# A change to a kernel

A Trainium2 kernel in raw Bass. Each change is traced through the code before it is run; then its result is given, and at the end why.

## The inputs

From the reference program:

~~~python
kernel_name = 'mk_adaln_attn_ffn_d2_seqx_r8_6e4ce1'
~~~

The reference program's inputs, by name, type and shape:

~~~text
x: float32 [8, 256, 128]
cond_1024: float32 [8, 128]
L0_cond_WQ_w: float32 [128, 1024]
L0_cond_WQ_b: float32 [1024]
L0_cond_WK_w: float32 [128, 1024]
L0_cond_WK_b: float32 [1024]
L0_cond_WV_w: float32 [128, 1024]
L0_cond_WV_b: float32 [1024]
L0_cond_WO_w: float32 [1024, 128]
L0_cond_WO_b: float32 [128]
L0_attn_Wqkv: float32 [128, 3072]
L0_attn_Wout: float32 [1024, 128]
L0_attn_bout: float32 [128]
L0_cond2_W_ir: float32 [128, 128]
L0_cond2_W_iz: float32 [128, 128]
L0_cond2_W_in: float32 [128, 128]
L0_cond2_b_ir: float32 [128]
L0_cond2_b_iz: float32 [128]
L0_cond2_b_in: float32 [128]
L0_cond2_W_hr: float32 [128, 128]
L0_cond2_W_hz: float32 [128, 128]
L0_cond2_W_hn: float32 [128, 128]
L0_cond2_b_hn: float32 [128]
L0_ffn_router_w: float32 [8, 128]
L0_ffn_W1: float32 [8, 128, 512]
L0_ffn_b1: float32 [8, 512]
L0_ffn_W2: float32 [8, 512, 128]
L0_ffn_b2: float32 [8, 128]
L1_cond_W: float32 [128, 256]
L1_cond_b: float32 [128]
L1_cond_alpha: float32 [128]
L1_attn_w_q12: float32 [128, 256]
L1_attn_w_k12: float32 [128, 256]
L1_attn_w_v: float32 [128, 128]
L1_attn_lambda_q1: float32 [128]
L1_attn_lambda_k1: float32 [128]
L1_attn_lambda_q2: float32 [128]
L1_attn_lambda_k2: float32 [128]
L1_cond2_weight: float32 [128, 128]
L1_ffn_gate_w: float32 [8, 128]
L1_ffn_wg: float32 [8, 512, 128]
L1_ffn_wu: float32 [8, 512, 128]
L1_ffn_wd: float32 [8, 128, 512]
~~~

## The kernel

This version passes the check below. Parts that the changes do not touch are left out, as marked.

~~~python
from contextlib import ExitStack
import concourse.bass as bass
from concourse import mybir
F32 = mybir.dt.float32
BF16 = mybir.dt.bfloat16
I32 = mybir.dt.int32
ACT = mybir.ActivationFunctionType
ALU = mybir.AluOpType
AX = mybir.AxisListType
P = 128
B, T, D = 8, 256, 128
TOK = B * T
NBLK = TOK // P
HEADS, HD = 16, 64
INNER = HEADS * HD
NC = INNER // P
E = 8
# ... lines 18 to 23 stand in the diff
                      ("lq1", 1), ("lk1", 1), ("lq2", 1), ("lk2", 1), ("b1", E * NF), ("cond", B),
                      ("router", E), ("gate", E), ("b2_0", 1)):
    ROWS[_name] = (_at, _count)
    _at += _count
NROWS = _at
class Net:
    pass
def allocate(nc, ctx):
    n = Net()
    def sb(name, shape, dt=F32):
        return ctx.enter_context(nc.sbuf_tensor(name, shape, dt))
    n.sb = sb
    n.xT = sb("xT", [P, TOK])
    n.cols = sb("cols", [P, P])
# ... lines 38 to 44 stand in the diff
    n.wq12 = sb("wq12", [P, 2 * D])
# ... lines 46 to 52 stand in the diff
    n.load_x = ctx.enter_context(nc.semaphore("load_x"))
    n.load_local = ctx.enter_context(nc.semaphore("load_local"))
    n.load_later = ctx.enter_context(nc.semaphore("load_later"))
# ... lines 56 to 62 stand in the diff
             ("bo", a["L0_cond_WO_b"]), ("bout", a["L0_attn_bout"]),
             ("alpha", a["L1_cond_alpha"]), ("lq1", a["L1_attn_lambda_q1"]), ("lk1", a["L1_attn_lambda_k1"]),
             ("lq2", a["L1_attn_lambda_q2"]), ("lk2", a["L1_attn_lambda_k2"])]
    with ExitStack() as local:
        def sem(name):
            return local.enter_context(nc.semaphore(name))
        rows_done = sem("rows_done"); ident_base = sem("ident_base"); ident_done = sem("ident_done")
        x_turned = sem("x_turned"); x_kept = sem("x_kept")
        rows = local.enter_context(nc.sbuf_tensor("rows", [NROWS, P], F32))
# ... lines 72 to 74 left out
        with nc.Block() as block:
            @block.sync
            def _(sp):
                for name, src in small:
                    r0, k = ROWS[name]
                    sp.dma_start(rows[r0:r0 + k, :], src.rearrange("(r d) -> r d", d=P)).then_inc(n.load_small, 16)
                r0, k = ROWS["b1"]
                sp.dma_start(rows[r0:r0 + k, :], a["L0_ffn_b1"].rearrange("e (c f) -> (e c) f", f=P)).then_inc(n.load_small, 16)
                for name, src in (("cond", "cond_1024"), ("router", "L0_ffn_router_w"), ("gate", "L1_ffn_gate_w")):
                    r0, k = ROWS[name]
                    sp.dma_start(rows[r0:r0 + k, :], a[src]).then_inc(n.load_small, 16)
                r0 = ROWS["b2_0"][0]
                sp.dma_start(rows[r0:r0 + 1, :], a["L0_ffn_b2"][0:1, :]).then_inc(n.load_small, 16)
            @block.scalar
            def _(act):
                act.dma_start(xtok[:, :, :], a["x"].rearrange("b (i p) d -> p (b i) d", p=P)).then_inc(n.load_x, 16)
                for dst, key in ((wk, "L0_cond_WK_w"), (wv, "L0_cond_WV_w"), (wq, "L0_cond_WQ_w")):
                    act.dma_start(dst[:, :], a[key]).then_inc(n.load_local, 16)
# ... lines 93 to 98 left out
                nc.scalar.activation(n.cols[:, 0:NROWS], turn_rows[:, :], ACT.Copy)
            @block.gpsimd
            def _(pool):
                pool.memset(n.ident[:, :], 0.0).then_inc(ident_base, 1)
                pool.wait_ge(ident_base, 1)
                pool.affine_select(out=n.ident[:, :], in_=n.ident[:, :], compare_op=ALU.not_equal, fill=1.0,
                                   base=0, pattern=[[-1, P]], channel_multiplier=1).then_inc(ident_done, 1)
                pool.wait_ge(ident_done, 1)
                pool.tensor_copy(n.identb[:, :], n.ident[:, :])
# ... lines 108 to 113 stand in the diff
                pe.wait_ge(ident_done, 1)
                pe.wait_ge(n.load_x, 16)
                for g in range(NBLK // 4):
                    if g >= 2:
                        pe.wait_ge(x_kept, g - 1)
                    for i in range(4):
                        mm = nc.tensor.transpose(turn[g % 2][:, i, :], xtok[:, 4 * g + i, :], n.ident[:, :])
                    mm.then_inc(x_turned, 1)
                pe.wait_ge(n.load_small, 16 * (len(small) + 5))
                nc.tensor.transpose(turn_rows[:, :], rows[:, :], n.ident[0:NROWS, 0:NROWS]).then_inc(rows_done, 1)
def local_attention(nc, n, a, yB, wq, wk, wv, wo, wqkv, wout):
    J = 3
    GB = 2
    W = GB * T
    NG = B // GB
    STEPS = NG * NC
# ... lines 130 to 133 left out
    SCALE = float(HD) ** -0.5
    with ExitStack() as local:
        def sb(name, shape, dt=F32):
            return local.enter_context(nc.sbuf_tensor(name, shape, dt))
        def ps(name, shape, dt=F32):
            return local.enter_context(nc.psum_tensor(name, shape, dt))
        def sem(name):
            return local.enter_context(nc.semaphore(name))
# ... lines 142 to 165 left out
        pj = [ps(f"pj{i}", [P, W]) for i in range(2)]
        bc = [ps(f"bc{i}", [P, W]) for i in range(2)]
        sc = ps("sc", [P, W])
        y_ps = ps("y_ps", [P, W])
        tok = ps("tok", [P, W])
        tr = ps("tr", [2 * 3 * HR, 2, W], BF16)
# ... lines 172 to 183 left out
        with nc.Block() as block:
            @block.sync
            def _(sp):
                sp.dma_start(wqkv[:, :], a["L0_attn_Wqkv"]).then_inc(n.load_linear, 16)
                sp.dma_start(wout[:, :, :], a["L0_attn_Wout"].rearrange("(c p) d -> p c d", p=P)).then_inc(n.load_linear, 16)
                for i, key in enumerate(("L0_cond2_W_ir", "L0_cond2_W_iz", "L0_cond2_W_in",
# ... lines 190 to 199 stand in the diff
                pool.memset(pick[:, :, :, :, :], 0.0).then_inc(const_a, 1)
                done = 1
                for j in range(J):
                    for part in range(3):
                        pool.wait_ge(const_a, done)
                        pool.affine_select(out=pick[:, j, :, :, :], in_=pick[:, j, :, :, :], compare_op=ALU.not_equal,
                                           fill=1.0, base=-HR * part - 3 * HR * (j % 2), pattern=[[-2, NC], [-1, 2], [0, HD]],
                                           channel_multiplier=1).then_inc(const_a, 1)
                        done += 1
            @block.tensor
            def _(pe):
# ... lines 211 to 216 left out
                def project(s, i):
                    if s >= STEPS:
                        return
                    g, c = divmod(s, NC)
# ... lines 221 to 439 left out
            def _(dve):
# ... lines 441 to 465 left out
                def product(s):
# ... lines 467 to 472 left out
                    three = bass.AP(one.tensor, one.offset, [one.ap[0], (1, J), *one.ap[1:]])
# ... lines 474 to 513 left out
                rows = prob[:, :, :, :].rearrange("p i j e -> p (i j) e")
# ... lines 515 to 523 left out
                def part_last(g):
                    dve.wait_ge(soft, 9 * g + 8)
                    nc.vector.tensor_tensor(rest2[:, :, :], rest1[:, :, :], parts[:, :, 1, :], ALU.subtract).then_inc(soft, 1)
# ... lines 527 to 580 left out
def linear_attention(nc, n, yB, wqkv, wout):
    SEG = T // P
# ... lines 583 to 585 left out
    W = P + 2
    GROUPS = ((0, 1, 2), (3, 4, 5), (6, 7))
    NG = len(GROUPS)
    with ExitStack() as local:
        def sb(name, shape, dt=F32):
            return local.enter_context(nc.sbuf_tensor(name, shape, dt))
        def ps(name, shape):
            return local.enter_context(nc.psum_tensor(name, shape, F32))
        def sem(name):
            return local.enter_context(nc.semaphore(name))
        kk = [sb(f"kk{i}", [P, SEG, INNER]) for i in range(2)]
        vv = [sb(f"vv{i}", [P, SEG, NC, W]) for i in range(2)]
# ... lines 598 to 603 left out
        heads = sb("l_heads", [P, SEG, INNER])
        headsT = sb("l_headsT", [P, NC, T])
        mask = sb("mask", [P, W])
        pj = [ps(f"lpj{i}", [P, 512]) for i in range(2)]
        kv_ps = [ps(f"kv_ps{i}", [P, 3, W]) for i in range(2)]
        att_ps = [ps(f"att_ps{i}", [P, 3, W]) for i in range(2)]
        t_ps = ps("lt_ps", [P, 4, P])
        out_ps = ps("out_ps", [P, T])
# ... lines 612 to 615 left out
        def kind(i):
            if i >= ELU:
                return "v", i - ELU
            return ("k", "q")[i // 2 % 2], 2 * (i // 4) + i % 2
        def elu_target(b, i):
            what, j = kind(i)
# ... lines 622 to 628 stand in the diff
                def project(b, i):
                    if b >= B:
                        return
                    g = PIECES * b + i
                    if g >= 2:
# ... lines 634 to 646 left out
                def key_values(b, j):
# ... lines 648 to 650 left out
                    for k, c in enumerate(GROUPS[j]):
                        for i in range(SEG):
                            mm = nc.tensor.matmul(kv_ps[g % 2][:, k, :], kk[b % 2][:, i, P * c:P * c + P],
                                                  vv[b % 2][:, i, c, :], start=(i == 0), stop=(i == SEG - 1))
                    mm.then_inc(kv_done, 1)
                def attend(b, j):
                    i, grp = divmod(j, NG)
                    g = 2 * NG * b + j
                    pe.wait_ge(kv_kept, NG * b + grp + 1)
# ... lines 660 to 665 left out
                def turn(b, j):
                    i, half = divmod(j, 2)
                    pe.wait_ge(normed, 2 * NG * b + NG * i + (2, 3)[half])
# ... lines 669 to 708 left out
            def _(act):
                act.wait_ge(const, 1)
                def keep(b, i):
# ... lines 712 to 731 left out
                def keep_turned(b, j):
                    i, half = divmod(j, 2)
# ... lines 734 to 754 left out
            def _(dve):
# ... lines 756 to 774 left out
                def keep_key_values(b, j):
# ... lines 776 to 780 left out
                    nc.vector.tensor_tensor(kv[:, c:c + k, :], kv_ps[g % 2][:, 0:k, :],
                                            mask[:, :].unsqueeze(1).broadcast_to([P, k, W]), ALU.mult).then_inc(kv_kept, 1)
                def normalise(b, j):
                    i, grp = divmod(j, NG)
# ... lines 785 to 814 left out
def gru_scan(nc, n, a, hist, w1, w2, diffT, logits):
    G = P // B
    GROUPS = T // G
    JOBS = GROUPS * E
    SEG = T // P
    FILL = 16
    b10, b20, r0 = ROWS["b1"][0], ROWS["b2_0"][0], ROWS["router"][0]
    with ExitStack() as local:
        def sb(name, shape, dt=F32):
            return local.enter_context(nc.sbuf_tensor(name, shape, dt))
        def sem(name):
            return local.enter_context(nc.semaphore(name))
        def ps(name, shape):
            return local.enter_context(nc.psum_tensor(name, shape, F32))
# ... lines 829 to 848 stand in the diff
        choice_kept = sem("g_choice_kept"); bias_in = sem("g_bias_in"); bias_kept = sem("g_bias_kept"); back_in = sem("g_back_in"); kept = sem("g_kept")
        def gate_slot(pre, s):
            return pre[s // G % 2][:, B * (s % G):B * (s % G) + B]
        def n_slot(s):
            return pre_n[s // G % 2][:, 16 * (s % G):16 * (s % G) + 16]
        def second(ap):
            return ap.rearrange("p (b two) -> p two b", two=2)[:, 1]
        def first(ap):
            return ap.rearrange("p (b two) -> p two b", two=2)[:, 0]
        def at_step(s):
# ... lines 859 to 867 stand in the diff
                sp.dma_start(w1[:, :, :], a["L0_ffn_W1"].rearrange("e d f -> d e f")).then_inc(n.load_experts, 16)
                sp.dma_start(w2[:, :, :, :], a["L0_ffn_W2"].rearrange("e (f p) d -> p e f d", p=P)).then_inc(n.load_experts, 16)
            @block.gpsimd
            def _(pool):
                pool.memset(hist[:, 16 * 40:], 0.0).then_inc(hist_zero, 1)
            @block.tensor
            def _(pe):
                pe.wait_ge(n.load_later, n.later_loads)
                pe.wait_ge(const, 4)
                def inputs(g, i):
                    if g >= 2 and i == 0:
                        pe.wait_ge(state, G * (g - 1) + 1)
                    nv = pre_n[g % 2][:, 0:256].rearrange("p (x two) -> p two x", two=2)
                    rv, zv = pre_r[g % 2][:, 0:P], pre_z[g % 2][:, 0:P]
                    out = (rv, zv, nv[:, 1], nv[:, 0], rv, zv, nv[:, 1])[i]
# ... lines 883 to 965 stand in the diff
                act.preload_act_table(ACT.Sigmoid)
                act.wait_ge(const, 4)
# ... lines 968 to 995 stand in the diff
                V.memset(hist[:, 0:16 * 40], 0.0).then_inc(const, 1)
                dve.wait_ge(const, 4)
                V.tensor_copy(second(at_step(0)), n.condT).then_inc(state, 1)
                dve.wait_ge(state, 1)
                def choose(g, k):
                    dve.wait_ge(logits_in, g + 1)
# ... lines 1002 to 1018 stand in the diff
                    dve.wait_ge(y_in, v + 1)
                    if e == 0:
                        if g:
                            dve.wait_ge(back_in, g)
                        V.tensor_copy(y0[:, :], y_ps)
                        dve.wait_ge(choosing, 4 * (g + 1))
                        V.tensor_scalar(diff[:, :], y_ps, choice[:, 0:1], None, ALU.mult).then_inc(summed, 1)
                    else:
                        dve.wait_ge(summed, v)
                        V.scalar_tensor_tensor(diff[:, :], y_ps, choice[:, e:e + 1], diff[:, :],
                                               ALU.mult, ALU.add).then_inc(summed, 1)
# ... lines 1030 to 1075 stand in the diff
    with ExitStack() as local:
        def sb(name, shape, dt=F32):
            return local.enter_context(nc.sbuf_tensor(name, shape, dt))
        def sem(name):
            return local.enter_context(nc.semaphore(name))
        wide = [P, NBLK, E]
        score, prob, mark, chosen = (sb(k, wide) for k in ("r_score", "r_prob", "r_mark", "r_chosen"))
        top, total, best, first = (sb(k, [P, NBLK]) for k in ("r_top", "r_total", "r_best", "r_first"))
# ... lines 1084 to 1088 left out
        iota_m8 = sb("iota_m8", [P, E])
        before = sb("before", [P, P])
# ... lines 1091 to 1096 left out
        rank, kept = sb("r_rank", [P, NBLK]), sb("r_kept", [P, NBLK])
# ... lines 1098 to 1102 left out
        diag_done = sem("r_diag_done"); spread = sem("r_spread"); totals_in = sem("r_totals"); totals_kept = sem("r_totals_kept"); adding = sem("r_adding"); summed = sem("r_summed"); added_in = sem("r_added_in");
        with ExitStack() as early:
            tp = early.enter_context(nc.psum_tensor("tp", [3 * E, TOK], BF16))
            tq = early.enter_context(nc.psum_tensor("tq", [3 * E, TOK], BF16))
            with nc.Block() as block:
                @block.gpsimd
                def _(pool):
                    pool.memset(before[:, :], 1.0).then_inc(const, 1)
                    pool.tensor_scalar(iota_m8[:, :], n.iota8[:, :], -float(E), None, ALU.add).then_inc(const, 1)
                    pool.wait_ge(const, 2)
                    pool.affine_select(out=before[:, :], in_=before[:, :], compare_op=ALU.is_gt, fill=0.0,
                                       base=0, pattern=[[-1, P]], channel_multiplier=1).then_inc(const, 1)
                    pool.memset(ones[:, :], 1.0)
                    pool.memset(zeros[:, :], 0.0)
                @block.scalar
                def _(act):
                    act.preload_act_table(ACT.Exp)
                    act.wait_ge(step, 2)
                    nc.scalar.activation(prob[:, :, :], score[:, :, :], ACT.Exp).then_inc(exp_done, 1)
                    act.wait_ge(turned, 2)
                    nc.scalar.activation(partsT[:, :], tp[:, :], ACT.Copy).then_inc(turned_kept, 1)
                @block.tensor
                def _(pe):
                    for src, dst, ready in ((picks, tq, 6), (parts, tp, 14)):
                        pe.wait_ge(step, ready)
                        for i in range(NBLK):
                            mm = nc.tensor.transpose(dst[:, P * i:P * i + P],
                                                     src[:, i, :, :].rearrange("p k e -> p (k e)"), n.identb[:, :])
                        mm.then_inc(turned, 1)
                @block.vector
                def _(dve):
                    at = [0]
                    def done(ins):
                        at[0] += 1
                        ins.then_inc(step, 1)
# ... lines 1138 to 1161 left out
        PIECE = 1024
        pieces = [(i, c0, min(PIECE, TOK - c0), k) for i in range(NBLK) for k, c0 in enumerate(range(P * i, TOK, PIECE))]
        NP = len(pieces)
        with ExitStack() as middle:
            rows = [middle.enter_context(nc.psum_tensor(f"rows{i}", [P, PIECE], F32)) for i in range(3)]
# ... lines 1167 to 1197 left out
                def _(act):
                    act.wait_ge(totals_in, 1)
                    nc.scalar.activation(cum[0][:, E:], totals[:, 0:(NBLK - 1) * E], ACT.Copy).then_inc(totals_kept, 1)
# ... lines 1201 to 1251 left out
            def _(pe):
                for m in range(4):
                    pe.wait_ge(diag_done, m + 1)
                    nc.tensor.matmul(keptB[m][:, :], ones[:, :], diag[:, 4 * m:4 * m + 4, :].rearrange("p i t -> p (i t)"),
                                     start=True, stop=True).then_inc(spread, 1)
            @block.gpsimd
            def _(pool):
                for m in range(2):
                    pool.wait_ge(added_in, m + 1)
                    x = n.xT[:, :].rearrange("p (t b) -> p t b", b=B)[:, :, 2 * m:2 * m + 2]
                    pool.tensor_tensor(x, added[m][:, :].rearrange("p (t b) -> p t b", b=2), x, ALU.add)
# ... lines 1263 to 1275 left out
def gate_scan(nc, n, a, s2, qk, vt, xt, wb, wgT, wuT, wdT):
    G = 32
# ... lines 1278 to 1284 left out
    SCALE = float(D) ** -0.25
    MOD_EPS = 1e-8
    plan, at = {}, 0
    def put(earliest, items):
        nonlocal at
        at = max(at, earliest)
# ... lines 1291 to 1304 left out
    with ExitStack() as local:
        def sb(name, shape, dt=F32):
            return local.enter_context(nc.sbuf_tensor(name, shape, dt))
        def sem(name):
            return local.enter_context(nc.semaphore(name))
# ... lines 1310 to 1318 left out
        pre = [local.enter_context(nc.psum_tensor(f"s_pre{i}", [P, 512], F32)) for i in range(2)]
# ... lines 1320 to 1322 left out
        spare = local.enter_context(nc.psum_tensor("spare", [P, 512], F32))
# ... lines 1324 to 1332 left out
        def second(ap):
            return ap.rearrange("p (b two) -> p two b", two=2)[:, 1]
        with nc.Block() as block:
            @block.sync
            def _(sp):
                sp.sem_clear(n.early_sems)
                for j, (key, dst, e) in enumerate(jobs):
                    if j >= RAW:
                        sp.wait_ge(jobs_turned, j - RAW + 1)
                    src = a[key][e]
                    src = src.rearrange("(f p) h -> p f h", p=P) if dst is not wdT else src.rearrange("h (f i) -> h f i", i=P)
                    sp.dma_start(raw[j % RAW][:, :, :], src).then_inc(ld[j % RAW], 16)
# ... lines 1345 to 1364 left out
            def _(pe):
# ... lines 1366 to 1379 left out
                for s in range(T):
# ... lines 1381 to 1396 left out
                    if s in plan:
# ... lines 1398 to 1405 left out
                        elif kind == "x":
                            for j in range(2):
                                tokens = n.xT[:, :].rearrange("p (t b) -> p b t", b=B)[:, k, P * j:P * j + P]
# ... lines 1409 to 1418 left out
                        else:
                            for j in range(2):
                                states = s2[:, B:B + B * P].rearrange("p (t b) -> p b t", b=B)[:, 2 * k + j]
# ... lines 1422 to 1427 left out
            def _(act):
# ... lines 1429 to 1432 left out
                for s in range(T):
# ... lines 1434 to 1444 left out
                    if s - 1 in plan:
                        i, kind, p, k = plan[s - 1]
                        act.wait_ge(pj_in, i + 1)
                        scale = 1.0
# ... lines 1449 to 1453 left out
                        elif kind == "w":
                            out, src, scale = wb[:, k, :], pj[i % 2][:, 0:D + E], ys[:, k:k + 1]
                        elif kind == "qk":
                            scale = -SCALE if k < 2 else 1.0
# ... lines 1458 to 1483 left out
def diff_attention(nc, n, s2, qk, vt, xt, wb, mt, mrow):
# ... lines 1485 to 1487 left out
    SEG = T // P
# ... lines 1489 to 1492 left out
    with ExitStack() as local:
        def sb(name, shape, dt=F32):
            return local.enter_context(nc.sbuf_tensor(name, shape, dt))
        def ps(name):
            return local.enter_context(nc.psum_tensor(name, [P, 512], F32))
        def sem(name):
            return local.enter_context(nc.semaphore(name))
# ... lines 1500 to 1505 left out
        diff = [sb(f"diff{i}", [P, T]) for i in range(2)]
        diffT = [sb(f"diffT{i}", [P, SEG, P]) for i in range(2)]
# ... lines 1508 to 1527 left out
        with nc.Block() as block:
# ... lines 1529 to 1543 left out
            def _(pe):
# ... lines 1545 to 1551 left out
                for i, row in enumerate(("lk1", "lk2")):
                    r0 = ROWS[row][0]
                    mm = nc.tensor.matmul(o_ps[0][:, i:i + 1], lq[:, i, :], n.cols[:, r0:r0 + 1], start=True, stop=True)
                mm.then_inc(lam_in, 1)
                def values(k):
# ... lines 1557 to 1561 left out
                    for j in range(2):
                        states = s2[:, B * (P + 1):B * (T + 1)].rearrange("p (t b) -> p b t", b=B)[:, 2 * k + j]
# ... lines 1564 to 1623 left out
            def _(act):
# ... lines 1625 to 1642 left out
                def keep(u):
                    act.wait_ge(t_in, u + 1)
                    if u >= 2:
                        act.wait_ge(o_in, u - 1)
                    nc.scalar.activation(diffT[u % 2][:, :, :], t_ps[u % 2], ACT.Copy).then_inc(t_kept, 1)
# ... lines 1648 to 1662 left out
            def _(dve):
                V = nc.vector
                for i, row in enumerate(("lq1", "lq2")):
                    r0 = ROWS[row][0]
# ... lines 1667 to 1724 left out
            def _(sp):
                for b in range(B):
                    sp.wait_ge(m_kept, b + 1)
                    sp.dma_start(mrow[T * b:T * b + T, :].rearrange("(i p) d -> p i d", p=P),
                                 mt[:, SEG * b:SEG * b + SEG, 0:D]).then_inc(n.m_stored, 16)
def sparse_experts(nc, n, xt, mt, mrow, yrow, wgT, wuT, wdT, out):
# ... lines 1731 to 1739 left out
    with ExitStack() as local:
        def sb(name, shape, dt=F32):
            return local.enter_context(nc.sbuf_tensor(name, shape, dt))
        def ps(name, shape, dt=F32):
            return local.enter_context(nc.psum_tensor(name, shape, dt))
        def sem(name):
            return local.enter_context(nc.semaphore(name))
        y0, y1 = sb("y_top", [P, NBLK, D]), sb("y_next", [P, NBLK, D])
        val, mark, one, two, both = (sb(k, wide) for k in ("m_val", "m_mark", "m_one", "m_two", "m_both"))
        v1, v2, first, gap, p_exp, p_sum, p_top, p_next = (sb(k, [P, NBLK]) for k in (
            "m_v1", "m_v2", "m_first", "m_gap", "m_exp", "m_sum", "m_ptop", "m_pnext"))
        iota_m8 = sb("m_iota", [P, E])
# ... lines 1752 to 1768 left out
        xT = [sb(f"xgT{i}", [P, P]) for i in range(3)]
        gate = [sb(f"x_gate{i}", [P, FF]) for i in range(2)]
        hid = [sb(f"x_hid{i}", [P, FF]) for i in range(2)]
# ... lines 1772 to 1776 left out
        y_ps = bank_a[:, 0, :]
# ... lines 1778 to 2078 left out
            w1 = mid.enter_context(nc.sbuf_tensor("w1", [P, E, FF], F32))
            w2 = mid.enter_context(nc.sbuf_tensor("w2e", [P, E, NF, D], F32))
            hist = mid.enter_context(nc.sbuf_tensor("hist", [P, 16 * (T + P // B)], F32))
# ... lines 2082 to 2106 left out
    for name, value in inputs.items():
# ... lines 2108 to 2113 left out
~~~

## The check

Each version is built for the chip and then run in the instruction-level simulator with its race detector on. The run must end, and the outputs must be finite and agree with the reference within bounds. A version can fail by a data race, a semaphore race, a deadlock, NaN or inf, wrong values, a read of memory that it has not written, or a refusal by the build. The simulator fills memory that was never written with NaN and refuses most reads of bytes that still belong to an earlier tile.

## Change 1, to the kernel above

~~~diff
--- before.py
+++ after.py
@@ -18,6 +18,7 @@
 FF = 512
 NF = FF // P
 CAPACITY = -(-TOK * 5 // (E * 4))
+SPLIT = 32
 ROWS = {}
 _at = 0
 for _name, _count in (("bq", NC), ("bk", NC), ("bv", NC), ("bo", 1), ("bout", 1), ("alpha", 1),
@@ -38,7 +39,9 @@
     n.ident = sb("ident", [P, P])
     n.identb = sb("identb", [P, P], BF16)
     n.gru_w = sb("gru_w", [P, 6, P])
-    n.gru_b = sb("gru_b", [1, 4, P])
+    n.gru_b = sb("gru_b", [2 * SPLIT + 1, 4, P])
+    n.bias_parts = sb("bias_parts", [P, 5, P], BF16)
+    n.ones_b = sb("ones_b", [P, P], BF16)
     n.ones_row = sb("ones_row", [1, P])
     n.b_l1 = sb("b_l1", [1, P])
     n.l1w = sb("l1w", [P, 2 * D])
@@ -46,7 +49,7 @@
     n.wk12 = sb("wk12", [P, 2 * D])
     n.wv1 = sb("wv1", [P, D])
     n.wmod = sb("wmod", [P, D])
-    n.b2 = sb("b2", [E, D])
+    n.b2 = sb("b2", [2 * SPLIT + E, D])
     n.iota8 = sb("iota8", [P, E])
     n.condT = n.cols[:, ROWS["cond"][0]:ROWS["cond"][0] + B]
     n.load_small = ctx.enter_context(nc.semaphore("load_small"))
@@ -56,7 +59,7 @@
     n.load_experts = ctx.enter_context(nc.semaphore("load_experts"))
     n.m_stored = ctx.enter_context(nc.semaphore("m_stored"))
     n.load_linear = ctx.enter_context(nc.semaphore("load_linear"))
-    n.later_loads = 16 * 17
+    n.later_loads = 16 * 27
     return n
 def setup(nc, n, a, wq, wk, wv, wo):
     small = [("bq", a["L0_cond_WQ_b"]), ("bk", a["L0_cond_WK_b"]), ("bv", a["L0_cond_WV_b"]),
@@ -108,6 +111,8 @@
                 for e in range(E):
                     pool.memset(n.iota8[:, e:e + 1], float(e))
                 pool.memset(n.ones_row[:, :], 1.0)
+                pool.memset(n.ones_b[:, :], 1.0)
+                pool.memset(n.bias_parts[:, :, :], 0.0)
                 pool.memset(n.cols[:, NROWS:P], 0.0)
             @block.tensor
             def _(pe):
@@ -190,10 +195,11 @@
                                          "L0_cond2_W_hr", "L0_cond2_W_hz", "L0_cond2_W_hn")):
                     sp.dma_start(n.gru_w[:, i, :], a[key]).then_inc(n.load_later, 16)
                 for i, key in enumerate(("L0_cond2_b_hn", "L0_cond2_b_ir", "L0_cond2_b_iz", "L0_cond2_b_in")):
-                    sp.dma_start(n.gru_b[:, i, :], a[key].rearrange("(r d) -> r d", r=1)).then_inc(n.load_later, 16)
+                    for r in range(0, 3 * SPLIT, SPLIT):
+                        sp.dma_start(n.gru_b[r:r + 1, i, :], a[key].rearrange("(r d) -> r d", r=1)).then_inc(n.load_later, 16)
                 sp.dma_start(n.b_l1[:, :], a["L1_cond_b"].rearrange("(r d) -> r d", r=1)).then_inc(n.load_later, 16)
                 for dst, key in ((n.l1w, "L1_cond_W"), (n.wq12, "L1_attn_w_q12"), (n.wk12, "L1_attn_w_k12"),
-                                 (n.wv1, "L1_attn_w_v"), (n.wmod, "L1_cond2_weight"), (n.b2, "L0_ffn_b2")):
+                                 (n.wv1, "L1_attn_w_v"), (n.wmod, "L1_cond2_weight"), *((n.b2[r:r + E, :], "L0_ffn_b2") for r in range(0, 3 * SPLIT, SPLIT))):
                     sp.dma_start(dst[:, :], a[key]).then_inc(n.load_later, 16)
             @block.gpsimd
             def _(pool):
@@ -622,7 +628,29 @@
             if what == "k":
                 return kk[b % 2][:, j // 2, 512 * (j % 2):512 * (j % 2) + 512]
             return qq[b % 2][:, 2 * j:2 * j + 2, :].rearrange("p c t -> p (c t)")
+        bias_high = sb("bias_high", [2 * SPLIT + E, 4, P], BF16)
+        bias_rest = sb("bias_rest", [2 * SPLIT + E, 4, P])
+        bias_split = sem("bias_split")
         with nc.Block() as block:
+            @block.gpsimd
+            def _(pool):
+                pool.wait_ge(n.load_later, n.later_loads)
+                done = 0
+                for width, count, at in ((1, 4, 0), (E, 1, 4)):
+                    for part in range(3):
+                        rows = slice(SPLIT * part, SPLIT * part + width)
+                        value = n.gru_b[rows, :, :] if at == 0 else n.b2[rows, :].unsqueeze(1)
+                        high, rest = bias_high[rows, 0:count, :], bias_rest[rows, 0:count, :]
+                        for _ in range(part):
+                            pool.tensor_copy(high, value).then_inc(bias_split, 1)
+                            done += 1
+                            pool.wait_ge(bias_split, done)
+                            pool.tensor_tensor(rest, value, high, ALU.subtract).then_inc(bias_split, 1)
+                            done += 1
+                            pool.wait_ge(bias_split, done)
+                            value = rest
+                        pool.tensor_copy(n.bias_parts[rows, at:at + count, :], value).then_inc(bias_split, 1)
+                        done += 1
             @block.tensor
             def _(pe):
                 pe.wait_ge(n.load_linear, 32)
@@ -829,20 +857,19 @@
         pre_r = [ps(f"pre_r{i}", [P, 512]) for i in range(2)]
         pre_z = [ps(f"pre_z{i}", [P, 512]) for i in range(2)]
         pre_n = [ps(f"pre_n{i}", [P, 512]) for i in range(2)]
-        h_ps = ps("gh_ps", [P, NF, P])
-        y_bank = ps("gy_ps", [P, 4, P])
-        y_ps, turn_ps, diff_ps, logits_ps = (y_bank[:, i, :] for i in range(4))
-        rz = [sb(f"rz{i}", [P, 32]) for i in range(2)]
+        h_ps = ps("gh_ps", [P, 4, P])[:, 0:2, :]
+        y_ps = ps("gy_ps", [P, 512])[:, 0:P]
+        reset = [sb(f"reset{i}", [P, 16]) for i in range(2)]
         narg = [sb(f"narg{i}", [P, 16]) for i in range(2)]
-        keepz = [sb(f"keepz{i}", [P, 16]) for i in range(2)]
+        fresh = [sb(f"fresh{i}", [P, 16]) for i in range(2)]
         mix = [sb(f"mix{i}", [P, 16]) for i in range(2)]
         hid = [sb(f"ghid{i}", [P, NF, P]) for i in range(2)]
         diff, y0 = sb("g_diff", [P, D]), sb("g_y0", [P, D])
-        top, mark, first_e, choice = sb("g_top", [P, 1]), sb("g_mark", [P, E]), sb("g_first", [P, 1]), sb("g_choice", [P, E])
-        choiceT = sb("g_choiceT", [E, P])
+        top, mark, first_e, choice = sb("g_top", [P, 1]), sb("g_mark", [P, E]), sb("g_first", [P, 1]), sb("g_choice", [P, P])
+        choiceT = sb("g_choiceT", [P, P], BF16)
         iota_m8, zero_hot = sb("g_iota", [P, E]), sb("g_zero_hot", [P, E])
         const = sem("g_const"); r_pre = sem("r_pre"); z_pre = sem("z_pre"); n_pre = sem("n_pre")
-        r_done = sem("r_done"); z_done = sem("z_done"); narg_done = sem("narg_done"); n_done = sem("n_done"); z_used = sem("z_used")
+        r_done = sem("r_done"); z_done = sem("z_done"); narg_done = sem("narg_done"); n_done = sem("n_done"); mixed = sem("mixed")
         state = sem("state"); hist_zero = sem("hist_zero"); all_logits = sem("all_logits")
         h_in = sem("g_h_in"); h_done = sem("g_h_done"); y_in = sem("g_y_in"); summed = sem("g_summed")
         logits_in = sem("g_logits"); choosing = sem("g_choosing"); choice_in = sem("g_choice_in")
@@ -859,9 +886,11 @@
             return hist[:, 16 * s:16 * s + 16]
         def tokens(g):
             return second(hist[:, 16 * (G * g + 1):16 * (G * (g + 1) + 1)])
-        def jobs_at(s):
-            return divmod(s - G, G)
-        STEPS = T + G + 5
+        def spare(grp, k):
+            at = P * (k + 1)
+            return pre_r[grp % 2][:, at:at + P]
+        HALVES = 2 * JOBS
+        STEPS = T + G + 2
         with nc.Block() as block:
             @block.sync
             def _(sp):
@@ -883,83 +912,81 @@
                     if i < 3:
                         lhsT, rhs = n.gru_w[:, i, :], n.xT[:, P * g:P * g + P]
                     else:
-                        lhsT, rhs = n.gru_b[:, i - 3, :], n.ones_row[:, :]
+                        lhsT, rhs = n.bias_parts[:, i - 3, :], n.ones_b[:, :]
                     nc.tensor.matmul(out, lhsT, rhs, start=(i < 3), stop=False, skip_group_check=True)
-                def hidden(v):
-                    g, e = divmod(v, E)
-                    if v:
-                        pe.wait_ge(h_done, NF * v)
-                    for f in range(NF):
-                        mm = nc.tensor.matmul(h_ps[:, f, :], w1[:, e, P * f:P * f + P], tokens(g), start=True, stop=True)
+                def hidden(u):
+                    v, half = divmod(u, 2)
+                    grp, e = divmod(v, E)
+                    if u == 0:
+                        pe.wait_ge(n.load_experts, 32)
+                    else:
+                        pe.wait_ge(h_done, 2 * u)
+                    for f in (2 * half, 2 * half + 1):
+                        mm = nc.tensor.matmul(h_ps[:, f % 2, :], w1[:, e, P * f:P * f + P], tokens(grp), start=True, stop=True)
                     mm.then_inc(h_in, 1)
-                def output(v):
-                    g, e = divmod(v, E)
-                    pe.wait_ge(h_done, NF * (v + 1))
-                    if v:
+                def output(u):
+                    v, half = divmod(u, 2)
+                    e = v % E
+                    pe.wait_ge(h_done, 2 * (u + 1))
+                    if half == 0 and v:
                         pe.wait_ge(summed, v)
-                    for f in range(NF):
+                    for f in (2 * half, 2 * half + 1):
                         mm = nc.tensor.matmul(y_ps, hid[v % 2][:, f, :], w2[:, e, f, :], start=(f == 0), stop=(f == NF - 1))
-                    mm.then_inc(y_in, 1)
+                    if half:
+                        mm.then_inc(y_in, 1)
                 def work(s):
-                    g, k = jobs_at(s)
-                    if g < 0:
+                    if s < G:
                         for _ in range(FILL):
                             nc.tensor.matmul(y_ps, n.identb[:, :], n.identb[:, :], start=True, stop=True)
                         return
-                    v = (s - G) // 2
-                    if k % 2 == 0 and v < JOBS:
-                        if v == 0:
-                            pe.wait_ge(n.load_experts, 32)
-                        hidden(v)
-                    if s == G + 3:
-                        pe.wait_ge(choosing, 2)
-                    if k % 2 == 1 and 0 <= v - 1 < JOBS:
-                        output(v - 1)
-                    if k == 1 and g < GROUPS:
-                        if g:
-                            pe.wait_ge(bias_kept, g)
-                        nc.tensor.matmul(logits_ps, tokens(g), n.cols[:, :], start=True, stop=True).then_inc(logits_in, 1)
-                    if k == 3 and g:
-                        pe.wait_ge(summed, E * g)
-                        if g < GROUPS:
-                            pe.wait_ge(choosing, 4 * g + 2)
-                        nc.tensor.transpose(diff_ps, diff[:, :], n.ident[:, :])
-                        nc.tensor.transpose(turn_ps, y0[:, :], n.ident[:, :]).then_inc(back_in, 1)
-                    if k == 5 and g < GROUPS:
-                        pe.wait_ge(choosing, 4 * (g + 1))
-                        if g:
-                            pe.wait_ge(kept, 2 * g)
-                        nc.tensor.transpose(turn_ps[0:E, :], choice[:, :], n.ident[:, :]).then_inc(choice_in, 1)
-                    if k == 7 and g < GROUPS:
-                        pe.wait_ge(choice_kept, g + 1)
-                        nc.tensor.matmul(turn_ps, n.b2[:, :], choiceT[:, :], start=True, stop=True).then_inc(bias_in, 1)
+                    grp, k = divmod(s - G, G)
+                    if s - G < HALVES:
+                        hidden(s - G)
+                    if 0 <= s - G - 1 < HALVES:
+                        output(s - G - 1)
+                    if k == 0 and grp < GROUPS:
+                        nc.tensor.matmul(spare(grp, 2)[:, 0:E], tokens(grp), n.cols[:, r0:r0 + E], start=True, stop=True).then_inc(logits_in, 1)
+                    if k == 2 and grp:
+                        pe.wait_ge(summed, E * grp)
+                        if grp < GROUPS:
+                            pe.wait_ge(choosing, 4 * (grp + 1))
+                        nc.tensor.transpose(spare(grp, 1), diff[:, :], n.ident[:, :])
+                        nc.tensor.transpose(spare(grp, 0), y0[:, :], n.ident[:, :]).then_inc(back_in, 1)
+                    if k == 2 and grp < GROUPS:
+                        pe.wait_ge(choosing, 4 * (grp + 1))
+                        nc.tensor.transpose(spare(grp, 2), choice[:, :], n.ident[:, :]).then_inc(choice_in, 1)
+                    if k == 5 and grp < GROUPS:
+                        pe.wait_ge(choice_kept, grp + 1)
+                        pe.wait_ge(kept, 2 * grp)
+                        nc.tensor.matmul(spare(grp, 2), n.bias_parts[:, 4, :], choiceT[:, :], start=True, stop=True).then_inc(bias_in, 1)
                 for i in range(7):
                     inputs(0, i)
                 for s in range(STEPS):
                     if s < T:
                         h = second(hist[:, 16 * s:16 * (s + G)]).rearrange("p (s b) -> p s b", b=B)
-                        at = 16 * (s % G)
                         at8 = B * (s % G)
-                        r_out, z_out = (pre[s // G % 2][:, at8:at8 + P].rearrange("p (s b) -> p s b", b=B) for pre in (pre_r, pre_z))
-                        n_out = first(pre_n[s // G % 2][:, at:at + 16 * G]).rearrange("p (s b) -> p s b", b=B)
+                        z_out = pre_z[s // G % 2][:, at8:at8 + P].rearrange("p (s b) -> p s b", b=B)
+                        now = second(at_step(s))
                         if s == 24:
                             pe.wait_ge(hist_zero, 1)
                         pe.wait_ge(state, s + 1)
-                        for out, i, ready in ((r_out, 3, r_pre), (n_out, 5, n_pre), (z_out, 4, z_pre)):
-                            nc.tensor.matmul(out, n.gru_w[:, i, :], h, start=False, stop=True,
+                        for out, i, rhs, ready in ((gate_slot(pre_r, s), 3, now, r_pre), (first(n_slot(s)), 5, now, n_pre),
+                                                   (z_out, 4, h, z_pre)):
+                            nc.tensor.matmul(out, n.gru_w[:, i, :], rhs, start=False, stop=True,
                                              skip_group_check=True).then_inc(ready, 1)
                     elif s == T:
                         pe.wait_ge(state, T + 1)
+                        for m in range(NBLK):
+                            b, half = divmod(m, SEG)
+                            states = hist[:, 16:16 * (T + 1)].rearrange("p (t b two) -> p two b t", b=B, two=2)[:, 1]
+                            mm = nc.tensor.matmul(pre_r[0][:, E * m:E * m + E], states[:, b, P * half:P * half + P],
+                                                  n.cols[:, r0:r0 + E], start=True, stop=True)
+                        mm.then_inc(all_logits, 1)
                     work(s)
-                    if T < s <= T + NBLK:
-                        b, half = divmod(s - T - 1, SEG)
-                        states = hist[:, 16:16 * (T + 1)].rearrange("p (t b two) -> p two b t", b=B, two=2)[:, 1]
-                        mm = nc.tensor.matmul(pre_r[0][:, E * (s - T - 1):E * (s - T)], states[:, b, P * half:P * half + P],
-                                              n.cols[:, r0:r0 + E], start=True, stop=True)
-                        if s == T + NBLK:
-                            mm.then_inc(all_logits, 1)
                     g, i = s // G + 1, s % G - 9
                     if g < GROUPS and 0 <= i < 7:
+                        if i == 0 and g >= 2:
+                            pe.wait_ge(bias_kept, g - 1)
                         inputs(g, i)
             @block.scalar
             def _(act):
@@ -968,28 +995,30 @@
                 for s in range(STEPS):
                     if s < T:
                         act.wait_ge(r_pre, s + 1)
-                        nc.scalar.activation(second(rz[s % 2][:, 0:16]), gate_slot(pre_r, s), ACT.Sigmoid).then_inc(r_done, 1)
+                        nc.scalar.activation(second(reset[s % 2][:, :]), gate_slot(pre_r, s), ACT.Sigmoid).then_inc(r_done, 1)
                         act.wait_ge(z_pre, s + 1)
-                        nc.scalar.activation(second(rz[s % 2][:, 16:32]), gate_slot(pre_z, s), ACT.Sigmoid).then_inc(z_done, 1)
+                        nc.scalar.activation(second(fresh[s % 2][:, :]), gate_slot(pre_z, s), ACT.Sigmoid, scale=-1.0).then_inc(z_done, 1)
                         act.wait_ge(narg_done, s + 1)
-                        nc.scalar.activation(first(mix[s % 2][:, :]), second(narg[s % 2][:, :]), ACT.Tanh).then_inc(n_done, 1)
-                    v, odd = divmod(s - G, 2)
-                    if odd and 0 <= v < JOBS:
+                        nc.scalar.activation(first(mix[s % 2][:, :]), second(narg[s % 2][:, :]), ACT.Tanh, scale=-1.0).then_inc(n_done, 1)
+                    u = s - G
+                    if 0 <= u < HALVES:
+                        v, half = divmod(u, 2)
                         e = v % E
-                        act.wait_ge(h_in, v + 1)
+                        act.wait_ge(h_in, u + 1)
                         if v >= 2:
                             act.wait_ge(y_in, v - 1)
-                        for f in range(NF):
+                        for f in (2 * half, 2 * half + 1):
                             at = b10 + NF * e + f
-                            nc.scalar.activation(hid[v % 2][:, f, :], h_ps[:, f, :], ACT.Relu,
+                            nc.scalar.activation(hid[v % 2][:, f, :], h_ps[:, f % 2, :], ACT.Relu,
                                                  bias=n.cols[:, at:at + 1]).then_inc(h_done, 1)
             @block.vector
             def _(dve):
                 V = nc.vector
                 for i in range(2):
-                    V.memset(rz[i][:, :], 0.0)
-                    V.memset(keepz[i][:, :], 0.0)
+                    V.memset(reset[i][:, :], 0.0)
+                    V.memset(fresh[i][:, :], 0.0)
                     last = V.memset(mix[i][:, :], 0.0)
+                V.memset(choice[:, :], 0.0)
                 last.then_inc(const, 1)
                 V.tensor_scalar(iota_m8[:, :], n.iota8[:, :], -float(E), None, ALU.add).then_inc(const, 1)
                 V.tensor_scalar(zero_hot[:, :], n.iota8[:, :], 0.0, None, ALU.is_equal).then_inc(const, 1)
@@ -1002,17 +1031,19 @@
                     if g or k:
                         dve.wait_ge(choosing, 4 * g + k)
                     if k == 0:
-                        ins = V.tensor_reduce(top[:, :], logits_ps[:, r0:r0 + E], AX.X, ALU.max)
+                        ins = V.tensor_reduce(top[:, :], spare(g, 2)[:, 0:E], AX.X, ALU.max)
                     elif k == 1:
-                        ins = V.scalar_tensor_tensor(mark[:, :], logits_ps[:, r0:r0 + E], top[:, 0:1], iota_m8[:, :], ALU.is_equal, ALU.mult)
+                        ins = V.scalar_tensor_tensor(mark[:, :], spare(g, 2)[:, 0:E], top[:, 0:1], iota_m8[:, :], ALU.is_equal, ALU.mult)
                     elif k == 2:
                         ins = V.tensor_reduce(first_e[:, :], mark[:, :], AX.X, ALU.min)
                     else:
                         if g:
                             dve.wait_ge(choice_in, g)
                             dve.wait_ge(summed, E * g)
-                        ins = V.scalar_tensor_tensor(choice[:, :], iota_m8[:, :], first_e[:, 0:1], zero_hot[:, :],
-                                                     ALU.is_equal, ALU.subtract)
+                        three = [P, 3, E]
+                        ins = V.scalar_tensor_tensor(choice[:, 0:3 * SPLIT].rearrange("p (k c) -> p k c", c=SPLIT)[:, :, 0:E],
+                                                     iota_m8[:, :].unsqueeze(1).broadcast_to(three), first_e[:, 0:1],
+                                                     zero_hot[:, :].unsqueeze(1).broadcast_to(three), ALU.is_equal, ALU.subtract)
                     ins.then_inc(choosing, 1)
                 def add(v):
                     g, e = divmod(v, E)
@@ -1030,46 +1061,44 @@
                 def keep(g):
                     cols = slice(P * g, P * g + P)
                     dve.wait_ge(back_in, g + 1)
-                    V.scalar_tensor_tensor(n.xT[:, cols], turn_ps, n.cols[:, b20:b20 + 1], n.xT[:, cols],
+                    V.scalar_tensor_tensor(n.xT[:, cols], spare(g + 1, 0), n.cols[:, b20:b20 + 1], n.xT[:, cols],
                                            ALU.add, ALU.add).then_inc(kept, 1)
                     dve.wait_ge(bias_kept, g + 1)
-                    V.tensor_tensor(diffT[:, cols], diff_ps, diffT[:, cols], ALU.add).then_inc(kept, 1)
+                    V.tensor_tensor(diffT[:, cols], spare(g + 1, 1), diffT[:, cols], ALU.add).then_inc(kept, 1)
                 for s in range(STEPS):
                     if s < T:
                         p = s % 2
                         dve.wait_ge(r_done, s + 1)
                         dve.wait_ge(n_pre, s + 1)
-                        V.tensor_tensor_scan(narg[p][:, :], rz[p][:, 0:16], n_slot(s), 0.0,
+                        V.tensor_tensor_scan(narg[p][:, :], reset[p][:, :], n_slot(s), 0.0,
                                              ALU.mult, ALU.add).then_inc(narg_done, 1)
-                        z = second(rz[p][:, 16:32])
                         dve.wait_ge(z_done, s + 1)
-                        V.tensor_scalar(second(keepz[p][:, :]), z, -1.0, 1.0, ALU.mult, ALU.add).then_inc(z_used, 1)
-                        V.tensor_tensor(second(mix[p][:, :]), z, second(at_step(s)), ALU.mult).then_inc(z_used, 1)
-                        dve.wait_ge(z_used, 2 * s + 2)
+                        V.scalar_tensor_tensor(second(mix[p][:, :]), second(fresh[p][:, :]), 1.0, second(at_step(s)),
+                                               ALU.subtract, ALU.mult).then_inc(mixed, 1)
+                        dve.wait_ge(mixed, s + 1)
                         dve.wait_ge(n_done, s + 1)
-                        V.tensor_tensor_scan(at_step(s + 1), keepz[p][:, :], mix[p][:, :], 0.0,
-                                             ALU.mult, ALU.add).then_inc(state, 1)
-                    g, k = jobs_at(s)
-                    if g < 0:
+                        V.tensor_tensor_scan(at_step(s + 1), fresh[p][:, :], mix[p][:, :], 0.0,
+                                             ALU.mult, ALU.subtract).then_inc(state, 1)
+                    if s < G:
                         continue
-                    if k == 4 and g:
-                        keep(g - 1)
-                    if k == 2 and g < GROUPS:
-                        choose(g, 0)
-                        choose(g, 1)
-                    if k == 3 and g < GROUPS:
-                        choose(g, 2)
-                        choose(g, 3)
-                    if k == 6 and g < GROUPS:
-                        dve.wait_ge(choice_in, g + 1)
-                        V.tensor_copy(choiceT[:, :], turn_ps[0:E, :]).then_inc(choice_kept, 1)
-                    if k == 8 and g < GROUPS:
-                        dve.wait_ge(bias_in, g + 1)
-                        V.tensor_copy(diffT[:, P * g:P * g + P], turn_ps).then_inc(bias_kept, 1)
-                    v = (s - G) // 2 - 2
+                    grp, k = divmod(s - G, G)
+                    if k == 3 and grp:
+                        keep(grp - 1)
+                    if k == 4 and grp < GROUPS:
+                        dve.wait_ge(choice_in, grp + 1)
+                        V.tensor_copy(choiceT[:, :], spare(grp, 2)).then_inc(choice_kept, 1)
+                    if k == 5 and grp < GROUPS:
+                        dve.wait_ge(bias_in, grp + 1)
+                        V.tensor_copy(diffT[:, P * grp:P * grp + P], spare(grp, 2)).then_inc(bias_kept, 1)
+                    v = (s - G) // 2 - 1
                     if k % 2 == 0 and 0 <= v < JOBS:
                         add(v)
-                    if s == T + NBLK + 1:
+                    if k == 0 and grp < GROUPS:
+                        choose(grp, 0)
+                    if k == 1 and grp < GROUPS:
+                        for i in range(1, 4):
+                            choose(grp, i)
+                    if s == T + 1:
                         dve.wait_ge(all_logits, 1)
                         V.tensor_copy(logits[:, :, :].rearrange("p i e -> p (i e)"), pre_r[0][:, 0:NBLK * E])
 def route_top1(nc, n, logits, diffT):
~~~

### Trace

1. Inventory, in diff order.
- `SPLIT = 32`. `gru_b` becomes [65,4,128], `b2` becomes [72,128]; new `bias_parts` and `ones_b` (bf16).
- `later_loads` goes from 16·17 to 16·27.
- Setup: Pool memsets `ones_b` and `bias_parts`.
- Local attention: bias loads are repeated at rows 0, 32, 64.
- Linear attention: a Pool block splits the biases into three bf16 parts, with `bias_split`.
- gru_scan: `y_bank` goes; `spare(grp,k)` uses columns 128.. of `pre_r[grp%2]`. `rz`, `keepz`, `z_used` give way to `reset`, `fresh`, `mixed`. `choice` is [P,P], `choiceT` bf16 [P,P]. Expert jobs are halved, `HALVES`=256, `STEPS = T + G + 2`. PE, ACT and DVE schedules are rewritten.

2. Does the load count match? gru_w 6, gru_b 4·3=12, b_l1 1, five other weights, b2 3: 27. It equals the constant.

3. Pool split. Part 0 copies value to bf16. Part 1 does copy, wait, subtract, wait, copy of rest. Part 2 does that twice, the second time with `value = rest`. The high part is rewritten only after the subtract that read it, by `pool.wait_ge(bias_split, done)`. Shapes are [1,4,128] and [8,1,128]. Rows of `bias_parts` not written here hold the setup memset, so the 128-row matmul reads no stale bytes. Whether another Pool function stands in that block lies in omitted lines. Shapes close.

4. PSUM banks: pre_r, pre_z, pre_n take 6, h_ps [P,4,P] is 2048 B, y 2048 B. Eight banks, exactly the space.

5. Do the `start=True` writes in spare columns break the r accumulation? The Trainium skill (PSUM) says a first matmul clears the written bits of the whole bank in the quadrants written. At step s, grp=(s-16)//16, so spare is `pre_r[grp%2]` while the active bank is `pre_r[(grp+1)%2]`. For s=32: grp=1, spare in bank 1, active bank 0. Inputs for group grp+2 enter the spare bank at s%16 = 9..15, after the last spare write at k=5, and wait for `bias_kept` ≥ grp+1. Bits survive until that group's steps are over.

6. Wide z matmul: z_out covers slots s..s+15, with h zero beyond step s. DVE writes step s+1 only after `z_done` ≥ s+1, which follows z_pre. r and n now add only `now`, one slot each. Both orderings hold.

7. GRU algebra. fresh = sigmoid(-a) = 1-z; mix odd = (fresh-1)·h = -z·h; mix even = tanh(-narg) = -n. Scan with subtract: even slot 0-(-n)=n, odd slot (1-z)n+zh. Correct. `mixed` ≥ s+1 and `n_done` cover both halves of mix.

8. Halves. hidden(u) waits `h_done` ≥ 2u before reusing two h slots. output(u) waits 2(u+1), and on half 0 `summed` ≥ v. hidden(0) is at s=16, output(0) at s=17, output(1) at s=18, and DVE add(0) at s=18 ((18-16)//2-1=0). Last: hidden(255) at s=271, output(255) at s=272, add(127) at s=272. All lie inside range(274).

9. Group handoff, middle trip grp=1: PE k=0 logits (s=32); DVE add(7), then choose(1,0); k=1 finishes choose, `choosing`=8. choose 3 needs `choice_in` ≥1 and `summed` ≥8, both there. PE k=2 waits `summed` ≥8 and `choosing` ≥8, transposes diff and y0, `back_in`=1. DVE add(8) at k=2 waits for it before overwriting y0. DVE keep(0) runs at k=3. No cycle.

10. `choice`: the [P,3,8] view writes columns 0..7, 32..39, 64..71; the DVE memset zeroed the rest. That memset has no increment of its own, but the later const increments on DVE follow it before the `const` ≥4 wait. Values -1, 0, 1 are exact in bf16. The bias product sums three parts per expert, matching the rows of slot 4.

11. Same-bank question: the choice transpose follows `back_in` in the same bank from which keep reads. For s<T, DVE at k=3 waits `n_pre` ≥ s+1, which PE issues after step k=2's work, so it is ordered. For grp=15 (s=258, 259) no scan runs. keep(14) waits only `back_in` ≥15, and the `choice_in` transpose into `spare(15,2)` is not ordered with the read of `spare(15,0)`. Columns differ, the bank is shared. In time, DVE first runs the y0 copy and the tensor_scalar of add(120), some hundred nanoseconds each, while the transpose is issued right away. A collision is possible in principle, unlikely in a run.

12. Does the last group get written back? GROUPS=16, so keep(15) needs grp=16, k=3: s = 16+256+3 = 275. Its transposes need k=2: s=274. The loop is `range(STEPS)` with STEPS=256+16+2=274, so the last s is 273, giving (16,1). Neither the PE `if k == 2 and grp` body nor `keep(grp - 1)` runs for grp=16. The old bound 277 gave last s=276, (16,4), which was exactly keep at k=4. No code after either loop does it; both loop ends are printed in the diff.

13. Consequence. The xT columns 1920..2047 (t=240..255, all batches) lack the y0 output and the b2_0 bias. The same diffT columns hold only the bias difference from `V.tensor_copy(diffT...)` at grp 15, k=5, without the summed expert difference. Everything there is written and finite. No wait depends on `back_in` 16 or `kept` 32 (the last `kept` wait is 30), so nothing hangs. Logits are complete: 16 matmuls at s=256, copied at s=257.

14. Weighing: the missing final write-back is certain on every schedule and drops a whole FFN contribution for one sixteenth of the tokens, which feed the second layer. The bank sharing in step 11 is only possible. The forecast is a run that ends with finite but wrong values.

Verdict before the run: it gives wrong values (chance of passing: 4 in 100).

### Result

The version failed with a data race.

~~~text
PsumBankConflict: PSUM bank conflict (core 0): DVE READ(pre_r1) and the earlier PE WRITE(pre_r1) both use PSUM bank 1, partitions 0-31, and nothing orders them: the earlier instruction is PE instruction #3256 and engine DVE is only synchronized with PE instructions through #3255.
Prior Instruction I-6965 :  PE Matmult wait:S[g_choosing]>=64 out=[dt.float32@pre_r1_set+384:[[512, 128], [1, 128]]] in=[dt.float32@ident_set:[[128, 128], [1, 128]], dt.float32@g_choice_set:[[128, 128], [1, 128]]] start_tensor_calc=True stop_tensor_calc=True is_transpose=True tile_size=(128, 128) tile_position=(0, 0)  update:S[g_choice_in]++1
Current Instruction I-12414 : DVE TensorScalarPtr wait:S[g_back_in]>=15 out=[dt.float32@xT_set+1792:[[2048, 128], [1, 128]]] in=[dt.float32@pre_r1_set+128:[[512, 128], [1, 128]], dt.float32@cols_set+87:[[128, 128], [1, 1]], dt.float32@xT_set+1792:[[2048, 128], [1, 128]]] op0=AluOpType.add reverse0=False op1=AluOpType.add reverse1=False apply_transpose=False is_tensor_scalar_addr=False is_scalar_tensor_tensor=True is_tensor_tensor_scan=False negate_second_output=False  update:S[g_kept]++1
~~~

## Trying a fix

Step 11 found it: `keep(14)` waits only `g_back_in` >= 15 and reads `pre_r1` +128, unordered with choice transpose #3256 into +384 of bank 1. The read must also wait on `choice_in`. Step 12's missing final write-back needs two more loop steps.

~~~diff
--- before.py
+++ after.py
@@ -891,5 +891,5 @@
             return pre_r[grp % 2][:, at:at + P]
         HALVES = 2 * JOBS
-        STEPS = T + G + 2
+        STEPS = T + G + 4
         with nc.Block() as block:
             @block.sync
@@ -1062,4 +1062,5 @@
                     cols = slice(P * g, P * g + P)
                     dve.wait_ge(back_in, g + 1)
+                    dve.wait_ge(choice_in, min(g + 2, GROUPS))
                     V.scalar_tensor_tensor(n.xT[:, cols], spare(g + 1, 0), n.cols[:, b20:b20 + 1], n.xT[:, cols],
                                            ALU.add, ALU.add).then_inc(kept, 1)
~~~

`choice_in` 16 orders `keep(14)` after the last `PE` write before the bias matmul, which itself waits on `kept`. The transpose needs only `choosing` from k=1, so no cycle arises; `min` caps the count at 16. `STEPS` 276 reaches s=275 and `keep(15)`. Its transposes enter `pre_r0` after `summed` 128, behind the logits copy. The remaining risk is a fault in left-out lines or later phases that this stop hid. Chance of passing: 87 in 100.

The patched version passed the check.

The run confirms that with both hunks the kernel passes in the simulator; it was not run on a chip. The new wait cures the conflict and gives up only the overlap of the reads of `keep(14)` with the choice transpose; for earlier groups the wait for `n_pre` already ordered them. A PE wait for `kept` before that transpose where it stands, at k == 2, would deadlock while s < T: DVE reaches `keep` at k == 3 only after the `n_pre` of that step, which PE issues after its k == 2 work. For such a wait in every group, with `keep` left at k == 3, the transpose would have to move to a later step, as it stood at k == 5 before the change. No run tested the `STEPS` hunk alone. "The transpose needs only `choosing`" is too narrow: it also queues behind the wait for `summed`.

## Why change 1 failed

The message and the Trainium skill (PSUM) give the rule: a TensorE write and a VectorE read must not meet in one bank and quadrant, whatever the columns. An overlap on a chip would raise an error and can corrupt the read; whether these overlap in time is not run. Before the change, `pe.wait_ge(kept, 2 * g)` at k == 5 held the choice transpose behind both `keep` reads.

The trace in hindsight. Step 11 reached the exact pair and the reason only grp 15 is exposed, then set it aside: "A collision is possible in principle, unlikely in a run." It assumed that the check needs the two accesses to meet in time. The check runs with its race detector on, and the message says "nothing orders them"; missing order is enough, so this fault was as certain as the other. Step 14 inherited the error by calling the bank sharing "only possible". The conflict also lies on the way, at s = 259, while wrong values can show only when the outputs are compared.

Step 12's second fault stands by the code, though no run shows it alone: the loop ends at s = 273, short of the last transposes at 274 and `keep(15)` at 275. The patched version has `STEPS = T + G + 4`, last s = 275, and does not have it. The other counts (27 loads, `h_done`, `summed`, `choosing`) recount correctly.

To carry over. When PSUM tiles are packed into one bank, check that each VectorE or ScalarE access is ordered by semaphores, one way or the other, against every PE write to the same bank and quadrant, also in the tail iterations where the main loop's waits no longer run. Estimated timing gives no order for a race detector.
